# Initialisation of the DRAM row buffer that feeds the expert blocks

A Trainium2 kernel in raw Bass, reviewed for correctness before it was run.

## The reference

~~~python
import numpy as np
import jax
import jax.numpy as jnp
def _softmax(x, axis=-1):
    return jax.nn.softmax(x, axis=axis)
def _gelu(x):
    return jax.nn.gelu(x, approximate=True)
def _silu(x):
    return jax.nn.silu(x)
def _sigmoid(x):
    return jax.nn.sigmoid(x)
def _layernorm(x, axis=-1, eps=1e-05):
    m = jnp.mean(x, axis=axis, keepdims=True)
    v = jnp.var(x, axis=axis, keepdims=True)
    return (x - m) / jnp.sqrt(v + eps)
def _scatter_add(tgt, idx, src, axis=0):
    return tgt.at[idx].add(src)
def _segment_sum(src, seg, n):
    return jax.ops.segment_sum(src, seg, n)
kernel_name = 'mk_xattn_ffn_d1_seqx_r8_c1ec95'
def setup_inputs(seed: int=0):
    np.random.seed(seed)
    _w = jnp.asarray
    def _rec_inputs():
        import jax
        import jax.numpy as jnp
        _rk = jax.random.key(seed)
        x = 7.22e-05 + 1 * jax.random.normal(jax.random.fold_in(_rk, 1), (32, 64, 256), jnp.float32)
        _lenS = 64 - jax.random.randint(jax.random.fold_in(_rk, 7), (32,), 0, max(1, 64 // 4) + 1, jnp.int32)
        _lenS2 = 64 - jax.random.randint(jax.random.fold_in(_rk, 8), (32,), 0, max(1, 64 // 4) + 1, jnp.int32)
        _ctx_1024P = jax.random.normal(jax.random.fold_in(_rk, 11), (32, 16, 128), jnp.float32)
        _ctx_1024c = jax.random.dirichlet(jax.random.fold_in(_rk, 511), 0.3 * jnp.ones((16,), jnp.float32), (32, 64))
        _ctx_1024t = jnp.einsum('bsk,bkd->bsd', _ctx_1024c, _ctx_1024P)
        _ctx_1024t = _ctx_1024t * jax.lax.rsqrt(jnp.mean(jnp.square(_ctx_1024t)) + 1e-12) * 0.953939
        ctx_1024 = -1.39393e-06 + 0.999914 * (_ctx_1024t + 0.3 * jax.random.normal(jax.random.fold_in(_rk, 611), (32, 64, 128), jnp.float32))
        fside_BxSx2_0 = jax.random.uniform(jax.random.fold_in(_rk, 12), (32, 64, 2), jnp.float32, 0.0, 0.999707)
        return (x, ctx_1024, fside_BxSx2_0)
    x, ctx_1024, fside_BxSx2_0 = _rec_inputs()
    def _L0_xattn_setup():
        import jax, jax.numpy as jnp
        import numpy as np
        DIM = 256
        CTX_DIM = 128
        N_HEADS = 32
        HEAD_DIM = DIM // N_HEADS
        POS_DIM = 2
        B, N, CTXN = (2, 256, 256)
        ROPE_BASE = 10000.0
        def apply_axial_rope(x, pos):
            b, n, h, d = x.shape
            p = pos.shape[-1]
            dpa = d // p
            half = dpa // 2
            freqs = ROPE_BASE ** (-jnp.arange(half, dtype=x.dtype) / half)
            ang = pos[..., :, None] * freqs
            cos = jnp.cos(ang)[:, :, None, :, :]
            sin = jnp.sin(ang)[:, :, None, :, :]
            xr = x.reshape(b, n, h, p, half, 2)
            x1, x2 = (xr[..., 0], xr[..., 1])
            out = jnp.stack([x1 * cos - x2 * sin, x1 * sin + x2 * cos], axis=-1)
            return out.reshape(b, n, h, d)
        key = jax.random.key(seed)
        ks = jax.random.split(key, 8)
        x = jax.random.normal(ks[0], (B, N, DIM), jnp.float32)
        ctx = jax.random.normal(ks[1], (B, CTXN, CTX_DIM), jnp.float32)
        pos_map = jax.random.uniform(ks[2], (B, N, POS_DIM), jnp.float32)
        ctx_pos_map = jax.random.uniform(ks[3], (B, CTXN, POS_DIM), jnp.float32)
        Wq = jax.random.normal(ks[4], (DIM, DIM), jnp.float32) / np.sqrt(DIM)
        Wkv = jax.random.normal(ks[5], (CTX_DIM, 2 * DIM), jnp.float32) / np.sqrt(CTX_DIM)
        Wout = jax.random.normal(ks[6], (DIM, DIM), jnp.float32) / np.sqrt(DIM)
        bout = jnp.zeros((DIM,), jnp.float32)
        return {'x': x, 'ctx': ctx, 'pos_map': pos_map, 'ctx_pos_map': ctx_pos_map, 'Wq': Wq, 'Wkv': Wkv, 'Wout': Wout, 'bout': bout}
    _L0_xattn_all = _L0_xattn_setup()
    _L0_xattn_in = {k: v for k, v in _L0_xattn_all.items() if k in ('Wq', 'Wkv', 'Wout', 'bout')}
    del _L0_xattn_all
    def _L0_ffn_setup():
        import jax, jax.numpy as jnp
        import numpy as np
        K_SKIP = 4
        NORM_TOPK = True
        key = jax.random.key(seed)
        k1, k2, k3, k4 = jax.random.split(key, 4)
        B, S, H, I, E = (1, 128, 256, 96, 64)
        hidden_states = jax.random.normal(k1, (B, S, H), dtype=jnp.float32)
        gate_weight = jax.random.normal(k2, (E, H), dtype=jnp.float32) * 0.02
        gate_up_proj = jax.random.normal(k3, (E, 2 * I, H), dtype=jnp.float32) * 0.02
        down_proj = jax.random.normal(k4, (E, H, I), dtype=jnp.float32) * 0.02
        return {'hidden_states': hidden_states, 'gate_weight': gate_weight, 'gate_up_proj': gate_up_proj, 'down_proj': down_proj}
    _L0_ffn_all = _L0_ffn_setup()
    _L0_ffn_in = {k: v for k, v in _L0_ffn_all.items() if k in ('gate_weight', 'gate_up_proj', 'down_proj')}
    del _L0_ffn_all
    return {'x': x, 'ctx_1024': ctx_1024, 'fside_BxSx2_0': fside_BxSx2_0, 'L0_xattn_Wq': _L0_xattn_in['Wq'], 'L0_xattn_Wkv': _L0_xattn_in['Wkv'], 'L0_xattn_Wout': _L0_xattn_in['Wout'], 'L0_xattn_bout': _L0_xattn_in['bout'], 'L0_ffn_gate_weight': _L0_ffn_in['gate_weight'], 'L0_ffn_gate_up_proj': _L0_ffn_in['gate_up_proj'], 'L0_ffn_down_proj': _L0_ffn_in['down_proj']}
def reference(x, ctx_1024, fside_BxSx2_0, L0_xattn_Wq, L0_xattn_Wkv, L0_xattn_Wout, L0_xattn_bout, L0_ffn_gate_weight, L0_ffn_gate_up_proj, L0_ffn_down_proj):
    import jax
    import jax.numpy as jnp
    def _L0_xattn_ref(x, ctx, pos_map, ctx_pos_map, Wq, Wkv, Wout, bout):
        import jax, jax.numpy as jnp
        import numpy as np
        DIM = 256
        CTX_DIM = 128
        N_HEADS = 32
        HEAD_DIM = DIM // N_HEADS
        POS_DIM = 2
        B, N, CTXN = (2, 256, 256)
        ROPE_BASE = 10000.0
        def apply_axial_rope(x, pos):
            b, n, h, d = x.shape
            p = pos.shape[-1]
            dpa = d // p
            half = dpa // 2
            freqs = ROPE_BASE ** (-jnp.arange(half, dtype=x.dtype) / half)
            ang = pos[..., :, None] * freqs
            cos = jnp.cos(ang)[:, :, None, :, :]
            sin = jnp.sin(ang)[:, :, None, :, :]
            xr = x.reshape(b, n, h, p, half, 2)
            x1, x2 = (xr[..., 0], xr[..., 1])
            out = jnp.stack([x1 * cos - x2 * sin, x1 * sin + x2 * cos], axis=-1)
            return out.reshape(b, n, h, d)
        b, n, _ = x.shape
        ctx_n = ctx.shape[1]
        q = (x @ Wq).reshape(b, n, N_HEADS, HEAD_DIM)
        k, v = jnp.split(ctx @ Wkv, 2, axis=-1)
        k = k.reshape(b, ctx_n, N_HEADS, HEAD_DIM)
        v = v.reshape(b, ctx_n, N_HEADS, HEAD_DIM)
        q = apply_axial_rope(q, pos_map)
        k = apply_axial_rope(k, ctx_pos_map)
        scale = 1.0 / np.sqrt(HEAD_DIM).astype(np.float32)
        logits = jnp.einsum('bqhd,bkhd->bhqk', q, k) * scale
        w = jax.nn.softmax(logits, axis=-1)
        attn = jnp.einsum('bhqk,bkhd->bqhd', w, v)
        attn = attn.reshape(b, n, N_HEADS * HEAD_DIM)
        return attn @ Wout + bout
    def _L0_ffn_ref(hidden_states, gate_weight, gate_up_proj, down_proj):
        import jax, jax.numpy as jnp
        import numpy as np
        K_SKIP = 4
        NORM_TOPK = True
        B, S, H = hidden_states.shape
        E = gate_weight.shape[0]
        x = hidden_states.reshape(-1, H)
        T = x.shape[0]
        router_logits = x @ gate_weight.T
        router_probs = jax.nn.softmax(router_logits.astype(jnp.float32), axis=-1)
        router_probs = router_probs.astype(router_logits.dtype)
        top_v, top_i = jax.lax.top_k(router_probs, K_SKIP)
        if NORM_TOPK:
            top_v = top_v / jnp.clip(top_v.sum(axis=-1, keepdims=True), 1e-12)
        combine = jnp.zeros((T, E), dtype=top_v.dtype).at[jnp.arange(T)[:, None], top_i].add(top_v)
        def body(acc, expert):
            w1, w2, we = expert
            gate, up = jnp.split(x @ w1.T, 2, axis=-1)
            h = jax.nn.silu(gate) * up @ w2.T
            return (acc + h * we[:, None], None)
        out, _ = jax.lax.scan(body, jnp.zeros_like(x), (gate_up_proj, down_proj, combine.T))
        return out.reshape(B, S, H)
    x = x + _L0_xattn_ref(_layernorm(x, axis=-1), ctx_1024, fside_BxSx2_0, fside_BxSx2_0, L0_xattn_Wq, L0_xattn_Wkv, L0_xattn_Wout, L0_xattn_bout)
    x = x + _L0_ffn_ref(_layernorm(x, axis=-1), L0_ffn_gate_weight, L0_ffn_gate_up_proj, L0_ffn_down_proj)
    return x
_drawn_inputs = setup_inputs
def setup_inputs(seed=0):
    import zlib
    import numpy as np
    out = dict(_drawn_inputs(seed))
    spreads = {'L0_xattn_bout': (0.0, 0.1)}
    factors = {'L0_ffn_gate_weight': 8.0, 'L0_ffn_gate_up_proj': 8.0, 'L0_ffn_down_proj': 8.0}
    for name, (base, spread) in spreads.items():
        noise = np.random.default_rng([zlib.crc32(name.encode()), seed]).standard_normal(out[name].shape)
        drawn = base * np.exp(spread * noise) if base else spread * noise
        out[name] = jnp.asarray(drawn.astype(out[name].dtype))
    for name, factor in factors.items():
        out[name] = (out[name] * factor).astype(out[name].dtype)
    return out
~~~

## The kernel before

This version passed the check below.

Parts that the change does not touch are left out, as marked.

~~~python
import math
import numpy as np
import concourse.bass as bass
from concourse import mybir
from contextlib import ExitStack
F32 = mybir.dt.float32
BF16 = mybir.dt.bfloat16
I32 = mybir.dt.int32
U32 = mybir.dt.uint32
ALU = mybir.AluOpType
ACT = mybir.ActivationFunctionType
AX = mybir.AxisListType
P = 128
BATCH, SEQ, DIM, CTX = 32, 64, 256, 128
HEADS, HD = 32, 8
EXPERTS, INNER, TOPK = 64, 96, 4
TOKENS = BATCH * SEQ
TILES = TOKENS // P
GROUPS = 4
HG = HEADS // GROUPS
PAIRS = HEADS // 2
PPG = PAIRS // GROUPS
EPS = 1e-5
SCALE = 1.0 / math.sqrt(HD)
TWO_PI = 2.0 * math.pi
ROW = DIM + 4
COL_DEST, COL_W, COL_EXP = DIM, DIM + 1, DIM + 2
BLOCKS = TOKENS * TOPK // P + EXPERTS
BG = 2
NG = 8
ROUND = BG * NG
NB = 8
C_ID, C_HM, C_IOTA, C_DEST, C_TRI, C_END = 0, 128, 136, 200, 204, 332
# ... lines 34 to 44 left out
def build(nc, x_d, ctxT_d, pos_d, wq_d, wk_d, wv_d, wo_d, bout_d, gate_d, gu_d, w2_d, const_d, blank_d, out_d):
    rows_d = nc.dram_tensor("rows_d", [BLOCKS * P, ROW], F32, kind="Internal").ap()
    res_d = nc.dram_tensor("res_d", [TOKENS * TOPK, DIM], F32, kind="Internal").ap()
    res_tok = res_d.rearrange("(t k) d -> t k d", k=TOPK)
    ctx = ExitStack()
    with ctx:
        def sb(name, shape, dt=F32):
            return ctx.enter_context(nc.sbuf_tensor(name, shape, dt))
        def sem(name):
            return ctx.enter_context(nc.semaphore(name))
        gu_sb = sb("gu_sb", [P, EXPERTS, 2, 2 * INNER])
        wq_sb = sb("wq_sb", [P, 2, DIM])
        wk_sb = sb("wk_sb", [P, DIM])
        wv_sb = sb("wv_sb", [P, 2, DIM // 2])
        wo_sb = sb("wo_sb", [P, 2, DIM])
        gate_sb = sb("gate_sb", [P, 2, EXPERTS])
        bout_sb = sb("bout_sb", [P, DIM])
        const = sb("const", [P, C_END])
        blank = sb("blank", [P, ROW])
        ident = const[:, C_ID:C_ID + P]
        hmask = const[:, C_HM:C_HM + HG]
        iota_e = const[:, C_IOTA:C_IOTA + EXPERTS]
        tri = sb("tri", [P, P], BF16)
        ones_bf = sb("ones_bf", [P, P], BF16)
        ones_e = sb("ones_e", [P, EXPERTS])
        neg_half = sb("neg_half", [P, 1])
        pos_sb = sb("pos_sb", [P, TILES, 2])
        ang = sb("ang", [P, 2, TILES, 4])
        turns = sb("turns", [P, 2, TILES, 4])
        trig = sb("trig", [P, 2, TILES, 4])
        nsin = sb("nsin", [P, TILES, 4])
        x_all = sb("x_all", [P, TILES, DIM])
        shared = sb("shared", [P, 8320])
        used = [0, 0]
        def part(phase, *dims):
            n = int(np.prod(dims))
            view = shared[:, used[phase - 1]:used[phase - 1] + n]
            used[phase - 1] += n
            names = "abcdef"[:len(dims)]
            return view.rearrange(f"p ({' '.join(names)}) -> p {' '.join(names)}", **dict(zip(names, dims)))
        ctxT = sb("ctxT", [P, 2, P])
        st1 = sb("st1", [P, 6])
        mv1 = sb("mv1", [P, 2])
        ve1 = sb("ve1", [P, 1])
        rstd1 = sb("rstd1", [P, 1])
        shift1 = sb("shift1", [P, 1])
        xhat = sb("xhat", [P, DIM])
        xhT = sb("xhT", [P, 2, P])
        k_sb = sb("k_sb", [P, DIM])
        k_cos = sb("k_cos", [P, DIM])
        k_sin = sb("k_sin", [P, DIM])
        k_rot = sb("k_rot", [P, DIM])
        q_sb = sb("q_sb", [P, DIM])
        q_cos = sb("q_cos", [P, DIM])
        q_sin = sb("q_sin", [P, DIM])
        q_rot = sb("q_rot", [P, DIM])
        q_diag = part(1, 2, GROUPS, P)
        k_mask = part(1, 2, GROUPS, HG, SEQ)
        v_pair = part(1, 2, 2, PAIRS, 2, HD + 1)
        mx = sb("mx", [P, 2, HG])
        shifted = part(1, 2, HG * SEQ)
        probT = part(1, 2, PPG, P)
        rsum = sb("rsum", [P, HEADS])
        attn = sb("attn", [P, DIM])
        attnT = sb("attnT", [P, 2, P])
        st2 = sb("st2", [P, 6])
        mv2 = sb("mv2", [P, 2])
        ve2 = sb("ve2", [P, 1])
        rstd2 = sb("rstd2", [P, 1])
        shift2 = sb("shift2", [P, 1])
        xh2 = sb("xh2", [P, 2, DIM])
        xh2T = sb("xh2T", [P, 2, P])
        nmx = sb("nmx", [P, 1])
        expl = sb("expl", [P, EXPERTS])
        esum = sb("esum", [P, 1])
        resum = sb("resum", [P, 1])
        probs = sb("probs", [P, EXPERTS])
        top8 = sb("top8", [P, 8])
        idx8 = sb("idx8", [P, 8], U32)
        idxf = sb("idxf", [P, TOPK])
        wsum = sb("wsum", [P, 1])
        wclip = sb("wclip", [P, 1])
        rwsum = sb("rwsum", [P, 1])
        chosen = sb("chosen", [P, TOPK, EXPERTS])
        taken = sb("taken", [P, EXPERTS], BF16)
        rows = sb("rows", [P, 2, TOPK, ROW])
        count = sb("count", [P, EXPERTS])
        room = sb("room", [P, EXPERTS])
        base = sb("base", [P, EXPERTS])
        base_room = sb("base_room", [P, EXPERTS])
        last = sb("last", [P, 1])
        rank = sb("rank", [P, EXPERTS])
        opens = sb("opens", [P, EXPERTS])
        newest = sb("newest", [P, EXPERTS])
        step_b = sb("step_b", [P, EXPERTS])
        spill = sb("spill", [P, EXPERTS])
        spill_b = sb("spill_b", [P, EXPERTS])
        open_b = sb("open_b", [P, EXPERTS])
        slot_e = sb("slot_e", [P, EXPERTS])
        slot_r = sb("slot_r", [P, EXPERTS])
        slot_ke = sb("slot_ke", [P, TOPK, EXPERTS])
        slot_k = sb("slot_k", [P, TOPK])
        slot_i = sb("slot_i", [P, 2, TOPK], I32)
        dest = sb("dest", [P, TOPK])
        xb = part(2, NG, BG, ROW)
        yb = part(2, NB, DIM)
        w2_sb = part(2, NB, DIM)[0:INNER]
        xbT = sb("xbT", [P, 2, 2, P])
        silu = sb("silu", [P, 2, INNER])
        hid = sb("hid", [P, 2, INNER])
        hidT = sb("hidT", [INNER, 2, P])
        NRES = 4
        gu_flat = gu_sb[:].rearrange("p e c n -> p (e c n)")
        res_cols = NRES * TOPK * DIM
        res = gu_flat[:, 0:res_cols].rearrange("p (j k d) -> p j k d", j=NRES, k=TOPK)
        fin = gu_flat[:, res_cols:res_cols + NRES * DIM].rearrange("p (j d) -> p j d", j=NRES)
        bank = [ctx.enter_context(nc.psum_tensor(f"bank{i}", [P, 512], F32)) for i in range(8)]
        ps_q, ps_kv, ps_o, ps_c = bank[0], bank[1], bank[6], bank[7]
        ps_s, ps_t = bank[2:4], bank[4:6]
        o_view = ps_o[:, 0:PAIRS * 2 * (HD + 1)].rearrange("p (h d) -> p h d", d=HD + 1)
        RANK = 256 + EXPERTS
        pp_xT, pp_gu, pp_hT, pp_y = bank[0:2], bank[2:4], bank[4:6], bank[6:8]
        const_in = sem("const_in"); weights_in = sem("weights_in"); later_in = sem("later_in"); pos_in = sem("pos_in")
        first_in = sem("first_in"); second_in = sem("second_in"); rest_in = sem("rest_in")
        ctx_in = [sem(f"ctx_in{p}") for p in range(2)]
        consts_ready = sem("consts_ready"); dve_const = sem("dve_const")
        angles_ready = sem("angles_ready"); trig_ready = sem("trig_ready")
        blank_rows = sem("blank_rows")
        gu_in = sem("gu_in")
        var1_ready = sem("var1_ready"); rstd1_ready = sem("rstd1_ready"); shift1_ready = sem("shift1_ready"); xhat_ready = sem("xhat_ready")
        xT_done = sem("xT_done"); xhT_ready = sem("xhT_ready")
        kv_done = sem("kv_done"); q_done = sem("q_done")
        k_in = sem("k_in"); q_in = sem("q_in"); kparts_ready = sem("kparts_ready"); qparts_ready = sem("qparts_ready")
        k_ready = sem("k_ready"); q_ready = sem("q_ready")
        kT_done = sem("kT_done"); qT_done = sem("qT_done")
        qdiag_ready = sem("qdiag_ready"); kmask_ready = sem("kmask_ready"); v_ready = sem("v_ready")
        s_done = sem("s_done"); max_ready = sem("max_ready"); shifted_ready = sem("shifted_ready")
        t_done = sem("t_done"); prob_ready = sem("prob_ready"); av_done = sem("av_done")
        rsum_ready = sem("rsum_ready"); attn_ready = sem("attn_ready")
        aT_done = sem("aT_done"); attnT_ready = sem("attnT_ready"); wo_done = sem("wo_done")
        bias_added = sem("bias_added"); x2_ready = sem("x2_ready")
        var2_ready = sem("var2_ready"); rstd2_ready = sem("rstd2_ready"); shift2_ready = sem("shift2_ready"); xh2_ready = sem("xh2_ready")
        slot_e_ready = sem("slot_e_ready"); step_ready = sem("step_ready"); open_ready = sem("open_ready")
        base_moved = sem("base_moved"); base_ready = sem("base_ready")
        x2T_done = sem("x2T_done"); xh2T_ready = sem("xh2T_ready"); router_done = sem("router_done")
        nmx_ready = sem("nmx_ready"); expl_ready = sem("expl_ready")
        taken_ready = sem("taken_ready"); rank_done = sem("rank_done"); rank_read = sem("rank_read"); slot_ready = sem("slot_ready")
        rowvals_ready = sem("rowvals_ready")
        scattered = [sem(f"scattered{p}") for p in range(2)]
        dve_step = sem("dve_step")
        passed = sem("passed")
        xb_in = [sem(f"xb_in{n}") for n in range(NG)]
        w2_in = [sem(f"w2_in{n}") for n in range(NB)]
        xbT_done = sem("xbT_done"); xbT_ready = sem("xbT_ready"); gu_done = sem("gu_done")
        silu_ready = sem("silu_ready"); hid_ready = sem("hid_ready"); hT_done = sem("hT_done")
        hidT_ready = sem("hidT_ready"); y_done = sem("y_done"); yb_ready = sem("yb_ready")
        y_scattered = [sem(f"y_scattered{n}") for n in range(NB)]
        res_in = [sem(f"res_in{j}") for j in range(NRES)]
        sum_ready = sem("sum_ready"); fin_ready = sem("fin_ready")
        fin_out = [sem(f"fin_out{j}") for j in range(NRES)]
        def factors(i):
            cos = trig[:, 1, bass.ds(i, 1), :].unsqueeze(3).to_broadcast([P, HEADS, 4, 2])
            return (cos, nsin[:, bass.ds(i, 1), :].to_broadcast([P, HEADS, 4]),
                    trig[:, 0, bass.ds(i, 1), :].to_broadcast([P, HEADS, 4]))
        def alone(eng):
            eng.sem_inc(passed, 1)
        INIT = BLOCKS // 8
        GU_STEP = EXPERTS // 8
        def pipeline(eng, step, total=None, full=0):
            def stages(i):
                on = {"L"} if i + 1 < TILES else set()
                return on | {name for lag, name in enumerate("ABVMRE") if 0 <= i - lag < TILES}
            def run(i, p, half, on, base):
                if total is None:
                    return step(i, p, half, on)
                return step(i, p, half, on, base)
            everything = set("LABVMRE")
            for i in range(5):
                n = run(i, i % 2, i // 2, stages(i), total)
                total = total + n if total is not None else None
            start = total
            with eng.Fori(2, TILES // 2 - 1) as twos:
                base = None if start is None else twos * (2 * full) + (start - 4 * full)
                n = run(twos * 2 + 1, 1, twos, everything, base)
                m = run(twos * 2 + 2, 0, twos + 1, everything, None if start is None else base + full)
                assert start is None or (n == full and m == full), (n, m)
            total = None if start is None else start + full * (TILES - 6)
            for i in range(TILES - 1, TILES + 5):
                n = run(i, i % 2, i // 2, stages(i), total)
                total = total + n if total is not None else None
        block = ctx.enter_context(nc.Block())
        @block.sync
        def _(sp):
            tiles = x_d.rearrange("(t p) d -> p t d", p=P)
            sp.dma_start(x_all[:, 0:1], tiles[:, 0:1]).then_inc(first_in, 16)
            sp.dma_start(pos_sb[:], pos_d.rearrange("(t p) a -> p t a", p=P)).then_inc(pos_in, 16)
            sp.dma_start(const[:], const_d).then_inc(const_in, 16)
            sp.dma_start(ctxT[:, 0], ctxT_d[:, 0:P]).then_inc(ctx_in[0], 16)
            sp.dma_start(wk_sb[:], wk_d).then_inc(weights_in, 16)
            sp.dma_start(wv_sb[:], wv_d).then_inc(weights_in, 16)
            sp.dma_start(wq_sb[:], wq_d).then_inc(weights_in, 16)
            sp.dma_start(x_all[:, 1:2], tiles[:, 1:2]).then_inc(second_in, 16)
            sp.dma_start(bout_sb[:], bout_d).then_inc(later_in, 16)
            sp.dma_start(wo_sb[:], wo_d).then_inc(later_in, 16)
            sp.dma_start(gate_sb[:], gate_d).then_inc(later_in, 16)
            sp.dma_start(blank[:], blank_d).then_inc(later_in, 16)
            sp.dma_start(x_all[:, 2:TILES], tiles[:, 2:TILES]).then_inc(rest_in, 16)
            sp.wait_ge(later_in, 16 * 4)
            view = rows_d.rearrange("(b p) c -> p b c", p=P)
            for k in range(8):
                reached(sp, kv_done, k // 2 + 1)
                sp.dma_start(view[:, k * INIT:(k + 1) * INIT, :],
                             blank[:].unsqueeze(1).to_broadcast([P, INIT, ROW])).then_inc(blank_rows, 16)
            for k in range(8):
                sp.wait_ge(kv_done, k + 5)
                r = slice(k * GU_STEP, (k + 1) * GU_STEP)
                sp.dma_start(gu_sb[:, r], gu_d[:, r]).then_inc(gu_in, 16)
            for p in range(2):
                sp.wait_ge(scattered[p], 16 * TOPK * TILES // 2)
            loads = rows_d.rearrange("(g j p) c -> g p j c", p=P, j=BG)
            def load_rows(rnd, n):
                if not isinstance(rnd, int) or rnd > 0:
                    for j in range(BG):
                        u = n * BG + j
                        sp.wait_ge(y_scattered[u % NB], ((rnd - 1) * (ROUND // NB) + u // NB + 1) * 16)
                sp.dma_start(xb[:, n], loads[bass.ds(rnd * NG + n, 1)].rearrange("g p j c -> (g p) j c")).then_inc(xb_in[n], 16)
            def load_down(rnd, n):
                sp.wait_ge(xb_in[n], (rnd + 1) * 16)
                alone(sp)
                for j in range(BG):
                    u = n * BG + j
                    e = sp.value_load(xb[0:1, n, j, COL_EXP:COL_EXP + 1].bitcast(I32), min_val=0, max_val=EXPERTS - 1)
                    reached(sp, y_done, rnd * ROUND + (u - NB + 1))
                    sp.dma_start(w2_sb[:, u % NB, :], w2_d[bass.ds(e, 1)].rearrange("e i d -> (e i) d")).then_inc(w2_in[u % NB], 16)
            AHEAD = 2
            for n in range(AHEAD):
                load_rows(0, n)
            for n in range(NG - AHEAD):
                load_rows(0, n + AHEAD)
                load_down(0, n)
            with sp.Fori(1, BLOCKS // ROUND) as rnd:
                for n in range(NG):
                    load_rows(rnd, n)
                    if n < AHEAD:
                        load_down(rnd - 1, n + NG - AHEAD)
                    else:
                        load_down(rnd, n - AHEAD)
            for n in range(NG - AHEAD, NG):
                load_down(BLOCKS // ROUND - 1, n)
            for n in range(NB):
                sp.wait_ge(y_scattered[n], BLOCKS // NB * 16)
            def load_results(i, j):
                reached(sp, fin_ready, i - NRES + 1)
                sp.dma_start(res[:, j], res_tok[bass.ds(i * P, P)]).then_inc(res_in[j], 16)
            for j in range(NRES):
                load_results(j, j)
            with sp.Fori(1, TILES // NRES) as fours:
                i = fours * NRES
                for j in range(NRES):
                    load_results(i + j, j)
        @block.gpsimd
        def _(pool):
            g = nc.gpsimd
            g.memset(neg_half[:], -0.5).then_inc(consts_ready, 1)
            g.memset(ones_e[:], 1.0).then_inc(consts_ready, 1)
            g.memset(ones_bf[:], 1.0).then_inc(consts_ready, 1)
            g.memset(q_diag[:], 0.0).then_inc(consts_ready, 1)
            g.memset(v_pair[:], 0.0).then_inc(consts_ready, 1)
            pool.wait_ge(consts_ready, 5)
            for h in range(2):
                r = slice(h * SEQ, (h + 1) * SEQ)
                g.memset(v_pair[r, :, :, :, h, HD:HD + 1].rearrange("p s b n o -> p (s b n) o"), 1.0).then_inc(consts_ready, 1)
            def rstd(var, out, ready, n, done):
                pool.wait_ge(ready, n)
                g.tensor_tensor(out[:], var[:], neg_half[:], ALU.pow).then_inc(done, 1)
            def rotate(i, src, cos_part, sin_part, out, parts_ready, ready):
                alone(pool)
                cos, sin_e, sin_o = factors(i)
                s, c, o = (x[:].rearrange("p (h c two) -> p h c two", c=4, two=2) for x in (src, cos_part, sin_part))
                g.tensor_tensor(c, s, cos, ALU.mult)
                g.tensor_tensor(o[:, :, :, 0], s[:, :, :, 1], sin_e, ALU.mult)
                g.tensor_tensor(o[:, :, :, 1], s[:, :, :, 0], sin_o, ALU.mult).then_inc(parts_ready, 1)
                pool.wait_ge(parts_ready, i + 1)
                g.tensor_tensor(out[:], cos_part[:], sin_part[:], ALU.add).then_inc(ready, 1)
            def dispatch(q, ks):
                for k in ks:
                    g.indirect_dma_start(rows_d, bass.IndirectOffsetOnAxis(ap=slot_i[:, q, k:k + 1], axis=0),
                                         rows[:, q, k, :], None).then_inc(scattered[q], 16)
            def step(i, p, half, on):
                if "E" in on:
                    pool.wait_ge(rowvals_ready, i - 4)
                    alone(pool)
                    pool.wait_ge(slot_ready, i - 4)
                    alone(pool)
                    if "B" in on:
                        dispatch(1 - p, range(2))
                if "M" in on:
                    reached(pool, xh2_ready, i - 3)
                    rstd(ve2, rstd2, var2_ready, i - 2, rstd2_ready)
                if "L" in on:
                    reached(pool, xhat_ready, i + 1)
                    rstd(ve1, rstd1, var1_ready, i + 2, rstd1_ready)
                if "A" in on:
                    pool.wait_ge(k_in, i + 1)
                    reached(pool, kT_done, i)
                    rotate(i, k_sb, k_cos, k_sin, k_rot, kparts_ready, k_ready)
                    pool.wait_ge(q_in, i + 1)
                    reached(pool, qT_done, i)
                    rotate(i, q_sb, q_cos, q_sin, q_rot, qparts_ready, q_ready)
                if "E" in on:
                    dispatch(1 - p, range(2 if "B" in on else 0, TOPK))
                if "A" in on:
                    if isinstance(i, int) and i == 0:
                        pool.wait_ge(later_in, 16 * 4)
                    pool.wait_ge(xhat_ready, i + 1)
                    tile = x_all[:, bass.ds(i, 1), :].rearrange("p o d -> p (o d)")
                    g.tensor_tensor(tile, tile, bout_sb[:], ALU.add).then_inc(bias_added, 1)
                if "R" in on:
                    pool.wait_ge(rank_read, i - 3)
                    g.tensor_tensor(slot_e[:], rank[:], base[:], ALU.add).then_inc(slot_e_ready, 1)
                    pool.wait_ge(step_ready, i - 3)
                    g.tensor_tensor(open_b[:], step_b[:], opens[:], ALU.mult).then_inc(open_ready, 1)
                    pool.wait_ge(open_ready, i - 3)
                    pool.wait_ge(slot_e_ready, i - 3)
                    g.tensor_tensor(base[:], base[:], open_b[:], ALU.add).then_inc(base_moved, 1)
                    pool.wait_ge(base_moved, i - 3)
                    g.tensor_tensor(base_room[:], base[:], room[:], ALU.add).then_inc(base_ready, 1)
                if isinstance(i, int) and i == 4:
                    pool.wait_ge(blank_rows, 16 * 8)
            pool.wait_ge(consts_ready, 7)
            rstd(ve1, rstd1, var1_ready, 1, rstd1_ready)
            pool.wait_ge(dve_const, 7)
            pipeline(pool, step)
            with pool.Fori(0, BLOCKS // ROUND) as rnd:
                for u in range(ROUND):
                    pool.wait_ge(yb_ready, rnd * ROUND + (u + 1))
                    alone(pool)
                    g.indirect_dma_start(
                        res_d, bass.IndirectOffsetOnAxis(ap=xb[:, u // BG, u % BG, COL_DEST:COL_DEST + 1].bitcast(I32), axis=0),
                        yb[:, u % NB, :], None, bounds_check=TOKENS * TOPK - 1, oob_is_err=False).then_inc(y_scattered[u % NB], 16)
        @block.scalar
        def _(act):
            a = nc.scalar
            def kmask_part(i, p, hs):
                for h in hs:
                    m = a.activation(k_mask[:, p, :, h, :], ps_kv[:, 0:256].rearrange("p (g k) -> p g k", g=GROUPS),
                                     ACT.Copy, scale=hmask[:, h:h + 1])
                return m
            def exp_group(i, g):
                n = i * GROUPS + g
                act.wait_ge(t_done, n + 1)
                reached(act, av_done, n - 1)
                a.activation(probT[:, g % 2].rearrange("p j q -> p (j q)"), ps_t[g % 2][:], ACT.Exp,
                             scale=SCALE).then_inc(prob_ready, 1)
            def turned_x(i):
                act.wait_ge(xT_done, i + 1)
                reached(act, q_done, i)
                a.copy(xhT[:].rearrange("p c t -> p (c t)"), ps_q[:, 0:256]).then_inc(xhT_ready, 1)
            def normed(out, x, rstd_, shift_):
                return a.activation(out, x, ACT.Identity, scale=rstd_[:, 0:1], bias=shift_[:, 0:1])
            def x_tile(i):
                return x_all[:, bass.ds(i, 1), :].rearrange("p o d -> p (o d)")
            def step(i, p, half, on):
                q = 1 - p
                if "L" in on:
                    reached(act, kv_done, i)
                    act.dma_start(ctxT[:, q, :], ctxT_d[:, bass.ds((i + 1) * P, P)]).then_inc(ctx_in[q], 16)
                if "V" in on:
                    exp_group(i - 2, 3)
                if "R" in on:
                    if not isinstance(i, int) or i >= 6:
                        act.wait_ge(scattered[p], 16 * TOPK * (half + -2))
                    act.wait_ge(xh2_ready, i - 3)
                    for k in range(2):
                        a.copy(rows[:, p, k, 0:DIM], xh2[:, p, :])
                if "A" in on:
                    act.wait_ge(kv_done, i + 1)
                    reached(act, kparts_ready, i)
                    a.copy(k_sb[:], ps_kv[:, 0:256]).then_inc(k_in, 1)
                if "R" in on:
                    for k in range(2, TOPK):
                        m = a.copy(rows[:, p, k, 0:DIM], xh2[:, p, :])
                    m.then_inc(rowvals_ready, 1)
                if "M" in on:
                    act.wait_ge(shift2_ready, i - 2)
                    reached(act, rowvals_ready, i - 4)
                    reached(act, x2T_done, i - 4)
                    normed(xh2[:, q, :], x_tile(i + -3), rstd2, shift2).then_inc(xh2_ready, 1)
                if "A" in on:
                    act.wait_ge(q_done, i + 1)
                    reached(act, qparts_ready, i)
                    a.copy(q_sb[:], ps_q[:, 256:512]).then_inc(q_in, 1)
                if "L" in on:
                    act.wait_ge(shift1_ready, i + 2)
                    reached(act, xT_done, i + 1)
                    normed(xhat[:], x_tile(i + 1), rstd1, shift1).then_inc(xhat_ready, 1)
                if "B" in on:
                    exp_group(i - 1, 0)
                if "M" in on:
                    act.wait_ge(x2T_done, i - 2)
                    reached(act, router_done, i - 3)
                    a.copy(xh2T[:].rearrange("p c t -> p (c t)"), ps_c[:, 0:256]).then_inc(xh2T_ready, 1)
                if "A" in on:
                    if not isinstance(i, int) or i >= 2:
                        act.wait_ge(av_done, GROUPS * (i - 1))
                    for h in range(2):
                        r = slice(h * SEQ, (h + 1) * SEQ)
                        m = a.copy(v_pair[r, p, :, :, h, 0:HD],
                                   ps_kv[r, 256:512].rearrange("p (b n d) -> p b n d", b=2, d=HD))
                    m.then_inc(v_ready, 1)
                if "B" in on:
                    exp_group(i - 1, 1)
                if "A" in on:
# ... lines 458 to 523 left out
        def _(dve):
# ... lines 525 to 544 left out
            NEAREST = 1.5 * 2.0 ** 23
            HI = 6.28125
# ... lines 547 to 558 left out
            v.memset(last[:], -1.0)
            v.memset(rows[:, :, :, COL_EXP + 1:ROW], 0.0)
            dve.wait_ge(trig_ready, 1)
            link(v.tensor_scalar(nsin[:], trig[:, 0], -1.0, None, ALU.mult))
# ... lines 563 to 568 left out
            def group_shift(i, g):
# ... lines 570 to 572 left out
                v.tensor_tensor(shifted[:, g % 2, :].rearrange("p (h k) -> p h k", h=HG), scores_of(g),
                                mx[:, g % 2, :].unsqueeze(2).to_broadcast([P, HG, SEQ]),
                                ALU.subtract).then_inc(shifted_ready, 1)
            def x_tile(i):
                return x_all[:, bass.ds(i, 1), :].rearrange("p o d -> p (o d)")
            def step(i, p, half, on, base_n):
# ... lines 579 to 582 left out
                B, V, M, R, L = (x in on for x in "BVMRL")
# ... lines 584 to 644 left out
                if R:
                    ch.sync()
                    ch.after(v.tensor_tensor(chosen[:], iota_e.unsqueeze(1).to_broadcast([P, TOPK, EXPERTS]),
                                             idxf[:].unsqueeze(2).to_broadcast([P, TOPK, EXPERTS]), ALU.is_equal))
                    ch.after(v.tensor_scalar(wclip[:], wsum[:], 1e-12, None, ALU.max))
                if R:
# ... lines 651 to 657 left out
                if V:
                    dve.wait_ge(rsum_ready, i - 1)
                    reached(dve, aT_done, i - 2)
                    v.tensor_tensor(attn[:].rearrange("p (h d) -> p h d", d=HD), o_view[:, :, 0:HD],
                                    rsum[:].unsqueeze(2).to_broadcast([P, HEADS, HD]), ALU.mult).then_inc(attn_ready, 1)
                if B:
                    group_max(i - 1, 2)
# ... lines 665 to 687 left out
                if R:
# ... lines 689 to 700 left out
                    ch.sync()
                    link(v.tensor_tensor(slot_ke[:], chosen[:], slot_r[:].unsqueeze(1).to_broadcast([P, TOPK, EXPERTS]), ALU.mult))
                    link(v.tensor_reduce(slot_k[:], slot_ke[:], AX.X, ALU.add))
                    if not isinstance(i, int) or i >= 6:
# ... lines 705 to 879 left out
def beats2(eng, stages):
    U = ROUND
# ... lines 882 to 893 left out
CHAIN_FULL = 23
def kernel(x, ctx_1024, fside_BxSx2_0, L0_xattn_Wq, L0_xattn_Wkv, L0_xattn_Wout, L0_xattn_bout,
# ... lines 896 to 908 left out
    const[:, C_TRI:C_TRI + P] = np.arange(P)[:, None] < np.arange(P)
    blank = np.zeros((P, ROW), np.int32)
    blank[:, COL_DEST] = 1 << 20
    arrays = {
        "x": lay(np.asarray(x).reshape(TOKENS, DIM)),
# ... lines 914 to 923 left out
        "const": const,
        "blank": blank.view(np.float32),
    }
    nc = bacc.Bacc("TRN2", target_bir_lowering=False, num_devices=1)
    aps = [nc.dram_tensor(f"in_{n}", a.shape, mybir.dt.from_np(a.dtype), kind="ExternalInput").ap() for n, a in arrays.items()]
    out = nc.dram_tensor("out", [TOKENS, DIM], F32, kind="ExternalOutput").ap()
# ... lines 930 to 933 left out
~~~

## The change

The expert phase reads fixed blocks of 128 rows from `rows_d`, and every row that no token fills must carry a destination beyond the bounds check, so that its result is dropped. The change writes only the four metadata columns of each row in advance: destination, weight, expert and spare. The 256 data columns are left to the token scatter. This cuts the fill from about 17 MB to about 0.26 MB of DMA writes during the attention phase.

~~~diff
--- before.py
+++ after.py
@@ -252,10 +252,10 @@
             sp.wait_ge(later_in, 16 * 4)
             view = rows_d.rearrange("(b p) c -> p b c", p=P)
             for k in range(8):
                 reached(sp, kv_done, k // 2 + 1)
-                sp.dma_start(view[:, k * INIT:(k + 1) * INIT, :],
-                             blank[:].unsqueeze(1).to_broadcast([P, INIT, ROW])).then_inc(blank_rows, 16)
+                sp.dma_start(view[:, k * INIT:(k + 1) * INIT, DIM:ROW],
+                             blank[:, DIM:ROW].unsqueeze(1).to_broadcast([P, INIT, ROW - DIM])).then_inc(blank_rows, 16)
             for k in range(8):
                 sp.wait_ge(kv_done, k + 5)
                 r = slice(k * GU_STEP, (k + 1) * GU_STEP)
                 sp.dma_start(gu_sb[:, r], gu_d[:, r]).then_inc(gu_in, 16)
~~~

## The check

The check is the build for the chip, then a run in the instruction-level simulator with its race detector on. The run must end, and the outputs must be finite and agree with the reference within bounds. The ways it can end:

A. it passes
B. a data race: two accesses to the same memory (SBUF, PSUM or DRAM) that nothing orders, a PSUM bank conflict among them
C. a semaphore race: a wait that different increments can meet, or an increment or clear that is not ordered with a wait and can change what the wait sees
D. deadlock or hang: instructions wait on each other for ever, whether the build finds the cycle, the simulator stops, or the run times out
E. NaN or inf turns up in an output or on the way
F. wrong values: finite, but they differ from the reference by more than the check allows
G. a read of memory that was never written or still holds another tile's data, or an access out of bounds
H. the build refuses the kernel: no space, an operand or instruction that the hardware rules do not allow, or a check of the builder such as low-precision accumulation
I. the chip stops the program with an error

## The review, before the run

**Sizes.** `BLOCKS = 2048*4/128 + 64 = 128`, so `rows_d` has 16384 rows of 260 floats. The fill now writes columns 256..259 of every row. The scatter writes complete 260-column rows, but only `TOKENS * TOPK = 8192` of them. The other 8192 rows therefore have columns 0..255 that nothing writes. `rows_d` is an Internal tensor, so no input initialises it.

**Operands of the new DMA.** Both sides are [128, 16, 4], and the last dimension is contiguous in 16-byte runs. The existing `pos_sb` load uses 8-byte runs and is accepted. There are 2048 runs per DMA, or 128 per engine over 16 engines, far below the HWDGE limit. Safe.

**Semaphores.** There are still eight DMAs of 16 increments, matching `pool.wait_ge(blank_rows, 16 * 8)`. The count and the single waiter are unchanged. Safe.

**Order of fill, scatter and load.** Pool waits for `blank_rows` at the end of step 4. Stage E first runs at step 5, so every `dispatch` follows the fill. SP waits on both `scattered[p]` at `16 * TOPK * TILES // 2` before `load_rows`. The narrower write is a subset of the old one, so it brings no new race.

**Metadata of padding rows.** COL_DEST is still `1 << 20`, beyond `bounds_check=TOKENS * TOPK - 1`. COL_EXP is still zero, so `value_load` stays in range. Weight zero is still written. Safe.

**Data of padding rows: least trust.** `load_rows` brings in whole rows, `xb[:, n]` from `loads[...]`, with all 260 columns. SP runs all 128 blocks in 8 rounds of 16, including blocks that no expert opened. Every partly filled expert block mixes real and padding rows, and unopened blocks are padding throughout. Formerly the padding data was zero. Now it is memory never written, which the simulator holds as NaN.

Dropping the result at the scatter protects only if each row stays independent until then. The names `xbT`, `pp_xT`, `hidT` and `pp_hT` show two TensorE transposes per block. The Trainium skill's page "TensorE: Matmul & The Clock Gate" describes a transpose as a matmul of the data against an identity, contracting over partitions.

Here the partitions are the rows of the block: `xbT[d, t] = sum over t' of xb[t', d] * I[t', t]`. By that description, a NaN at any padding row t' would give NaN * 0 = NaN in every column t, the real tokens' columns included. One padding row would then be enough to spoil its block. With 64 experts and 8192 assignments, almost every expert's last block has some.

If the transpose only moves data, the NaN stays in its own rows. It still passes through the gate/up matmul, the Silu, the hidden product and the down matmul. The zero weight does not clean it, since NaN * 0 is NaN. Only the final scatter drops it, so any finiteness check on an instruction would stop the run. No line visible in the excerpt cleans or masks `xb` before the transpose; the TensorE code of this phase is not shown.

**Other DRAM.** `res_d` needs no fill, because each token and choice slot receives exactly one row. `blank` is still loaded whole. The `kv_done` gates on the fill are unchanged.

**Numerics.** With zero padding the real rows were exact, so no tolerance question arises beyond the NaN.

**Verdict.** The metadata was not the only purpose of the old fill: it also kept finite numbers under the transposes. The likely first symptom is NaN in the expert phase. A direct complaint about the unwritten read is the main alternative. It passes only if rows stay isolated in the transposes and nothing checks intermediates, or if Internal DRAM starts out finite.

A 0.14, B 0.02, C 0.01, D 0.01, E 0.62, F 0.02, G 0.16, H 0.01, I 0.01

Forecast: E

## The result

The version produced NaN or inf.

~~~text
NonfiniteError: rows_d has 5376 nan elements, 8.076923076923077%
~~~

## Why

The fault is the narrowed fill. `view[:, k * INIT:(k + 1) * INIT, DIM:ROW]` writes columns 256..259 of each row of `rows_d` and leaves columns 0..255 alone. The tensor is declared `kind="Internal"`, so no input fills it, and the simulator holds never-written memory as NaN.

Only the token scatter writes the data columns. It writes whole rows, but it covers 2048 * 4 = 8192 of the `BLOCKS * P` = 16384 rows. The other 8192 rows keep 256 NaN columns each, beside four finite columns from the new fill.

The reader is `load_rows`, which takes complete rows: `sp.dma_start(xb[:, n], loads[bass.ds(rnd * NG + n, 1)]...)`. The view is `"(g j p) c -> g p j c"` with `j=BG`, so one load covers 2 * 128 = 256 rows of 260 columns, or 66560 elements.

The message fits one such load exactly. 5376 / 66560 is 8.0769 %, the printed percentage, and 5376 is 21 * 256. So 21 of the 256 rows were padding, each with its 256 data columns unwritten. The other 235 were complete. That no metadata column is counted shows that the narrow fill did its own part.

The tensor named is `rows_d`, the source of the DMA, not `xb` or a PSUM bank. The run therefore stopped at the load itself, before any transpose or matmul used these rows.

The NaN rows are not rows whose scatter was late. Before the first load SP waits on each `scattered[p]` for `16 * TOPK * TILES // 2` = 512. That is eight tiles of each parity, four scatters each, 16 per scatter. The pool starts scattering only after `pool.wait_ge(blank_rows, 16 * 8)`, and the change keeps that count.

No repair is shown. The smallest one is to put the two changed lines back, with `view[:, k * INIT:(k + 1) * INIT, :]` as destination and `blank[:]` as source. That text is the earlier version, which passed the check; no later run of it is shown. It is a cure: `blank` starts from `np.zeros((P, ROW), np.int32)`, so the padding rows again carry zeros in columns 0..255. Cleaning `xb` after the load would come too late for this message, since the source of the load is what was refused. The eight-way split, the `kv_done` gates and the `gu_in` loads that follow have nothing to do with the fault.

The evidence does not settle which load raised the error. `load_rows(0, 0)` comes first in SP's code, but the message gives no offset. Nor does it settle whether NaN in a padding row would have reached a real token's result, because the run ended first.

## On a chip

The code reads DRAM that it never writes, so on a chip columns 0..255 of the padding rows would hold whatever was left there; nothing shown says what that is. The skill page on TensorE gives a transpose as `out = in.T @ identity`, by which finite leftovers would add zero to the real rows and be dropped with their own rows as long as every later product stays finite, while a NaN or inf pattern, or an overflow before the second transpose, could spoil real rows of the same block. That harm is an inference from the page and the names in the code, not run.

## The review in hindsight

The letter was right. The deciding step was to count the writers: "The other 8192 rows therefore have columns 0..255 that nothing writes", joined to the observation that `load_rows` "brings in whole rows".

"The likely first symptom is NaN in the expert phase" holds as written, since `load_rows` opens that phase. The flaw lies in the argument before it, which let NaN travel through the load into the transposes and spent much on whether rows stay isolated there. The error names `rows_d`, and its 66560 elements are one `load_rows` transfer, so the check fired on the DMA's source. Row isolation never came into play.

The review did say that "any finiteness check on an instruction would stop the run", but it tied that to the matmul path and not to the first instruction that reads the rows. The 0.14 left for a pass leaned partly on that isolation.

## What to carry to other kernels

When an initialising write is narrowed, list every later reader of the buffer and compare its columns and rows with what the remaining writers cover. A scatter that fills only some rows does not replace a fill of all of them. That a row's result is thrown away at the end does not make its input safe to leave unwritten: here the simulator refused a load that contained such rows. The element count and percentage of such an error give the size of the access, which can identify the instruction.
